# A change to a kernel

A Trainium2 kernel in raw Bass. Each change is traced through the code before it is run; then its result is given, and at the end why.

## The inputs

From the reference program:

~~~python
kernel_name = 'mk_dlrm_tower_d1_rec_r8_f5af3c'
~~~

The reference program's inputs, by name, type and shape:

~~~text
dense_ctx: float32 [2048, 16]
ids: int32 [2048, 27]
tbl_0: float32 [1000, 128]
tbl_1: float32 [1250, 128]
tbl_2: float32 [1000, 128]
tbl_3: float32 [1000, 128]
tbl_4: float32 [1250, 128]
tbl_5: float32 [1250, 128]
tbl_6: float32 [125000, 128]
tbl_7: float32 [12500, 128]
tbl_8: float32 [1250, 128]
tbl_9: float32 [12500, 128]
tbl_10: float32 [1250, 128]
tbl_11: float32 [1250, 128]
tbl_12: float32 [1250, 128]
tbl_13: float32 [1250, 128]
tbl_14: float32 [1250, 128]
tbl_15: float32 [12500, 128]
tbl_16: float32 [1000, 128]
tbl_17: float32 [12500, 128]
tbl_18: float32 [1000, 128]
tbl_19: float32 [12500, 128]
tbl_20: float32 [1000, 128]
tbl_21: float32 [1250, 128]
tbl_22: float32 [12500, 128]
tbl_23: float32 [1000, 128]
tbl_24: float32 [1000, 128]
tbl_25: float32 [1000, 128]
tbl_26: float32 [1000, 128]
W_top1: float32 [367, 512]
b_top1: float32 [512]
W_top2: float32 [512, 256]
b_top2: float32 [256]
W_top3: float32 [256, 1]
~~~

## The kernel

This version passes the check below.

~~~python
from contextlib import ExitStack
import numpy as np
import concourse.bass as bass
from concourse import mybir
F32 = mybir.dt.float32
F32R = mybir.dt.float32r
I32 = mybir.dt.int32
ALU = mybir.AluOpType
ACT = mybir.ActivationFunctionType
P = 128
B, NF, D, CTX = 2048, 27, 128, 16
H1, H2 = 512, 256
TILES = 2
PAIRS = B // (TILES * P)
W = TILES * P
SIZES = [1000, 1250, 1000, 1000, 1250, 1250, 125000, 12500, 1250, 12500, 1250, 1250, 1250, 1250,
         1250, 12500, 1000, 12500, 1000, 12500, 1000, 1250, 12500, 1000, 1000, 1000, 1000]
MM_ROWS, CH = 1000, 8
MP = MM_ROWS // CH
NM = 8
MM_TABLES = [f for f in range(NF) if SIZES[f] == MM_ROWS][:NM]
GATHERED = [f for f in range(NF) if f not in MM_TABLES]
NG = len(GATHERED)
SLOTS = GATHERED + MM_TABLES
PARTS = 2
STAGES = 4
OH = 4
LOOK_TABLES, TR_TABLES = 2, 4
TR = [range(a, min(a + TR_TABLES, NG)) for a in range(0, NG, TR_TABLES)]
NT = len(TR)
LATE = range(NM - TR_TABLES, NM)
class Jobs:
    def __init__(self, look, look_by_dve, tr):
        self.look, self.tr, self.all = look, tr, look + TILES * tr
        self.bank = [k % 2 for k in range(look)] + TILES * list(range(tr))
        self.by_dve = look_by_dve + TILES * [k % 2 for k in range(tr)]
    def after_tile(self, t):
        return range(self.look + (t + 1) * self.tr)
EVERY = Jobs(NM // LOOK_TABLES, [0, 1, 0, 0], NT)
FINAL = Jobs((NM - len(LATE)) // LOOK_TABLES, [0, 1], NT + 1)
DVE_JOBS = sum(EVERY.by_dve)
ACT_JOBS = EVERY.all - DVE_JOBS
Q, G = 4, 32
GS = 8
STEPS = G // GS
SHIFTS, RUN = NF // 2, 9
PAIRS_CH = SHIFTS * RUN
KCH = NF // RUN
CTX_CH = [P - PAIRS_CH, CTX - (P - PAIRS_CH), 0]
K1 = [PAIRS_CH + n for n in CTX_CH]
JEXT = NF + SHIFTS
SLOT = 32
MLP_JOBS = 6
BANKS = 2
N1, N2 = H1 // P, H2 // P
LAST_LAYERS = [("z", 0), ("h1", 0), ("z", 1), ("h2", 0), ("h1", 1), ("y", 0), ("h2", 1), ("y", 1)]
def first_layer_rows():
    rows = np.zeros((P, KCH), np.int32)
    for c in range(KCH):
        for s in range(1, SHIFTS + 1):
            for r in range(RUN):
                i = c * RUN + r
                a, b = sorted((SLOTS[i], SLOTS[(i + s) % NF]))
                rows[(s - 1) * RUN + r, c] = b * (b - 1) // 2 + a
        for k in range(CTX_CH[c]):
            rows[PAIRS_CH + k, c] = NF * (NF - 1) // 2 + sum(CTX_CH[:c]) + k
    return rows
def dlrm_tower(nc, ids, ids_mm, w1_rows, ident_in, dense_ctx, tables, W1, b1, W2, b2, W3, out):
    with ExitStack() as ctx:
        def sb(name, shape, dt):
            return ctx.enter_context(nc.sbuf_tensor(name, shape, dt))
        def ps(name, shape):
            return ctx.enter_context(nc.psum_tensor(name, shape, F32))
        def sem(name):
            return ctx.enter_context(nc.semaphore(name))
        def sb_view(tile, first, dims, start=0, count=P):
            full = tile[:]
            pitch = full.ap[0][0]
            return bass.AP(full.tensor, start * pitch + first, [[pitch, count], *dims])
        ident = sb("ident", [P, P], F32)
        row_of = sb("row_of", [P, CH], F32)
        row_of_i = sb("row_of_i", [P, CH], I32)
        w1_idx = sb("w1_idx", [P, KCH], I32)
        w1_sb = sb("w1_sb", [P, KCH, H1], F32)
        w2_sb = sb("w2_sb", [P, N1, H2], F32)
        w3_sb = sb("w3_sb", [P, N2], F32)
        b1_sb = sb("b1_sb", [P, N1], F32)
        b2_sb = sb("b2_sb", [P, N2], F32)
        parts = sb("parts", [P, NM, PARTS, CH * D], F32R)
        idx = sb("idx", [P, TILES, NF], I32)
        rows = sb("rows", [P, TILES, NG, D], F32)
        late_rows = sb("late_rows", [P, TILES, len(LATE), D], F32)
        ids_b = sb("ids_b", [P, NM, W], I32)
        ids_f = sb("ids_f", [P, NM, W], F32)
        onehot = sb("onehot", [P, OH, CH, W], F32R)
        embT = sb("embT", [P, TILES, P, SLOT], F32)
        blocks = sb("blocks", [P, TILES, NF, G], F32)
        turned = sb("turned", [P, TILES, JEXT * 32], F32)
        z = sb("z", [P, TILES, KCH, P], F32)
        zT = sb("zT", [P, KCH, W], F32)
        h1 = sb("h1", [P, N1, W], F32)
        h2 = sb("h2", [P, N2, W], F32)
        y = sb("y", [1, W], F32)
        stage = [turned[:, t, 0:CH * D] for t in range(TILES)] + [
            sb_view(h1, 0, [[1, CH * D]]), sb_view(blocks, 0, [[1, CH * D]])]
        emb_ps = [ps(f"emb_ps{k}", [P, 512]) for k in range(2)]
        gram_ps = [ps(f"gram_ps{k}", [P, 2, 512]) for k in range(2)]
        mlp_ps = [ps(f"mlp_ps{k}", [P, 512]) for k in range(2)]
        s_const = sem("s_const")
        s_w1idx = sem("s_w1idx")
        s_w1 = sem("s_w1")
        s_stage = [sem(f"s_stage{k}") for k in range(STAGES)]
        s_high = sem("s_high")
        s_low = sem("s_low")
        s_rowi = sem("s_rowi")
        s_row = sem("s_row")
        s_pad = sem("s_pad")
        s_idx = [sem(f"s_idx{t}") for t in range(TILES)]
        s_idsb = sem("s_idsb")
        s_ids_a = sem("s_ids_a")
        s_conv_a = sem("s_conv_a")
        s_ctx = sem("s_ctx")
        s_rows = [[sem(f"s_rows{t}_{k}") for k in range(NT)] for t in range(TILES)]
        s_late = [sem(f"s_late{t}") for t in range(TILES)]
        pool_waited = sem("pool_waited")
        sp_waited = sem("sp_waited")
        s_ids = sem("s_ids")
        s_onehot = sem("s_onehot")
        emb_filled = sem("emb_filled")
        emb_act = sem("emb_act")
        emb_dve = sem("emb_dve")
        gram_filled = sem("gram_filled")
        gram_dve = sem("gram_dve")
        gram_act = sem("gram_act")
        s_turned = sem("s_turned")
        s_ext = sem("s_ext")
        s_z = sem("s_z")
        mlp_filled = sem("mlp_filled")
        mlp_moved = sem("mlp_moved")
        s_out = sem("s_out")
        def past(eng, s, value):
            if not (isinstance(value, int) and value <= 0):
                eng.wait_ge(s, value)
        def sweep(eng, body):
            body(0, True, False)
            with eng.Fori(1, PAIRS - 1) as p:
                body(p, False, False)
            body(PAIRS - 1, False, True)
        def emb_bank(jobs, job):
            bank = jobs.bank[job]
            return emb_ps[bank][:] if bank < 2 else gram_ps[bank // 2 - 1][:, bank % 2, :]
        def wait_moved(eng, p, jobs, job):
            by_dve = sum(jobs.by_dve[:job + 1])
            if jobs.by_dve[job]:
                eng.wait_ge(emb_dve, p * DVE_JOBS + by_dve)
            else:
                eng.wait_ge(emb_act, p * ACT_JOBS + job + 1 - by_dve)
        def lookup_views(k):
            return (sb_view(embT, NG + LOOK_TABLES * k, [[1, LOOK_TABLES], [SLOT, W]]),
                    emb_ps[k % 2][:].rearrange("d (f b) -> d f b", f=LOOK_TABLES))
        def row_views(jobs, t, k):
            n, slot = (len(TR[k]), TR[k][0]) if k < NT else (len(LATE), NG + LATE[0])
            return (sb_view(embT, t * P * SLOT + slot, [[1, n], [SLOT, P]]),
                    emb_bank(jobs, jobs.look + t * jobs.tr + k)[:, 0:n * P].rearrange("d (f b) -> d f b", f=n))
        def block_views(t, s, q):
            src = gram_ps[s % 2][q * 32:(q + 1) * 32, :, 0:4 * Q * NF].rearrange("i h (g c) -> i h g c", g=4)
            return (sb_view(blocks, t * NF * G + GS * s, [[4, 2], [1, 4], [G, NF]], q * 32, 32),
                    src[:, :, :, q * NF:(q + 1) * NF])
        block = ctx.enter_context(nc.Block())
        @block.sync
        def _(sp):
            def load_ids(p):
                src = ids_mm[:, bass.ts(p, W)]
                sp.dma_start(ids_b[:], src.partition_broadcast(P)).then_inc(s_idsb, 16)
            def load_first_ids(a, b, landed):
                sp.dma_start(ids_b[:, a:b, :], ids_mm[a:b, 0:W].partition_broadcast(P)).then_inc(landed, 16)
            def load_idx(p, t):
                sp.dma_start(idx[:, t, :], ids[bass.ts(p * TILES + t, P), :]).then_inc(s_idx[t], 16)
            def load_table(k):
                src = tables[MM_TABLES[k]].rearrange("(p c) d -> p (c d)", c=CH)
                sp.dma_start(stage[k % STAGES][0:MP, :], src).then_inc(s_stage[k % STAGES], 16)
            def store_y(p):
                sp.dma_start(out[bass.ts(p, W), :].rearrange("n o -> o n"), y[:]).then_inc(s_out, 16)
            sp.sem_inc(s_out, 16)
            load_idx(0, 0)
            load_idx(0, 1)
            load_first_ids(0, 2, s_ids_a)
            load_table(0)
            load_table(1)
            load_first_ids(2, NM, s_idsb)
            load_table(2)
            load_table(3)
            sp.dma_start(ident[:], ident_in).then_inc(s_const, 16)
            sp.dma_start(w1_idx[:], w1_rows).then_inc(s_w1idx, 16)
            sp.dma_start(w2_sb[:], W2.rearrange("(k p) n -> p k n", p=P)).then_inc(s_const, 16)
            with nc.allow_non_contiguous_dma(reason="short vectors, once"):
                sp.dma_start(w3_sb[:], W3.rearrange("(k p) n -> p (k n)", p=P)).then_inc(s_const, 16)
                sp.dma_start(b1_sb[:], b1.rearrange("(k p) -> p k", p=P)).then_inc(s_const, 16)
                sp.dma_start(b2_sb[:], b2.rearrange("(k p) -> p k", p=P)).then_inc(s_const, 16)
            for k in range(STAGES, NM):
                sp.wait_ge(s_high, k - STAGES + 1)
                sp.wait_ge(s_low, k - STAGES + 1)
                load_table(k)
            def body(p, first, last):
                if not last:
                    sp.wait_ge(s_ids, p + 1)
                    load_ids(p + 1)
                if first:
                    sp.wait_ge(s_pad, 1)
                past(sp, mlp_filled, (p - 1) * MLP_JOBS + TILES)
                src = dense_ctx[bass.ts(p, W), :].rearrange("(t p) c -> p t c", p=P)
                for c in range(KCH):
                    if CTX_CH[c]:
                        at = sum(CTX_CH[:c])
                        sp.dma_start(z[:, :, c, PAIRS_CH:PAIRS_CH + CTX_CH[c]], src[:, :, at:at + CTX_CH[c]]
                                     ).then_inc(s_ctx, 16)
                if not last:
                    for t in range(TILES):
                        for k in range(NT):
                            sp.wait_ge(s_rows[t][k], (p + 1) * 16 * len(TR[k]))
                            sp.sem_inc(sp_waited, 1)
                        load_idx(p + 1, t)
                if not first:
                    sp.wait_ge(mlp_moved, BANKS + p * MLP_JOBS)
                    store_y(p - 1)
            sweep(sp, body)
            sp.wait_ge(mlp_moved, BANKS + (PAIRS - 1) * MLP_JOBS + len(LAST_LAYERS))
            store_y(PAIRS - 1)
            sp.wait_ge(s_out, (PAIRS + 1) * 16)
        @block.gpsimd
        def _(pool):
            pool.iota(row_of_i[:], [[1, CH]], base=0, channel_multiplier=CH).then_inc(s_rowi, 1)
            def load_w1():
                pool.wait_ge(s_w1idx, 16)
                for c in range(KCH):
                    n = K1[c]
                    pool.indirect_dma_start(w1_sb[0:n, c, :], None, W1,
                                            bass.IndirectOffsetOnAxis(w1_idx[0:n, c:c + 1], 0)
                                            ).then_inc(s_w1, 16)
            def body(p, first, last):
                for t in range(TILES):
                    pool.wait_ge(s_idx[t], (p + 1) * 16)
                    for k in range(NT):
                        past(pool, emb_filled, (p - 1) * EVERY.all + EVERY.look + t * NT + k + 1)
                        pool.sem_inc(pool_waited, 1)
                        for n in TR[k]:
                            f = GATHERED[n]
                            pool.indirect_dma_start(rows[:, t, n, :], None, tables[f],
                                                    bass.IndirectOffsetOnAxis(idx[:, t, f:f + 1], 0)
                                                    ).then_inc(s_rows[t][k], 16)
                    if last:
                        for n, f in enumerate(LATE):
                            g = MM_TABLES[f]
                            pool.indirect_dma_start(late_rows[:, t, n, :], None, tables[g],
                                                    bass.IndirectOffsetOnAxis(idx[:, t, g:g + 1], 0)
                                                    ).then_inc(s_late[t], 16)
                if first:
                    load_w1()
            sweep(pool, body)
        @block.scalar
        def _(act):
            def split_high(k):
                act.wait_ge(s_stage[k % STAGES], 16 * (k // STAGES + 1))
                nc.scalar.activation(parts[0:MP, k, 0, :], stage[k % STAGES][0:MP, :], ACT.Copy).then_inc(s_high, 1)
            def move_lookup(p, k):
                act.wait_ge(emb_filled, p * EVERY.all + k + 1)
                nc.scalar.activation(*lookup_views(k), ACT.Copy).then_inc(emb_act, 1)
            def move_rows(p, jobs, t, k):
                act.wait_ge(emb_filled, p * EVERY.all + jobs.look + t * jobs.tr + k + 1)
                nc.scalar.activation(*row_views(jobs, t, k), ACT.Copy).then_inc(emb_act, 1)
            def move_z(p, t):
                act.wait_ge(mlp_filled, p * MLP_JOBS + t + 1)
                nc.scalar.activation(zT[:, :, t * P:(t + 1) * P],
                                     mlp_ps[t][:, 0:KCH * P].rearrange("k (c b) -> k c b", c=KCH),
                                     ACT.Copy).then_inc(mlp_moved, 1)
            def bias_relu(dst, bias, p, job, ns):
                act.wait_ge(mlp_filled, p * MLP_JOBS + job + 1)
                for m, n in enumerate(ns):
                    last = nc.scalar.activation(dst[:, n, :], mlp_ps[job % 2][:, m * W:(m + 1) * W], ACT.Relu,
                                                bias=bias[:, n:n + 1])
                last.then_inc(mlp_moved, 1)
            def move_y(p):
                act.wait_ge(mlp_filled, (p + 1) * MLP_JOBS)
                act.wait_ge(s_out, (p + 1) * 16)
                nc.scalar.activation(y[:], mlp_ps[1][0:1, 0:W], ACT.Copy).then_inc(mlp_moved, 1)
            def keep_blocks(p, t, s):
                step = t * STEPS + s
                act.wait_ge(gram_filled, p * TILES * STEPS + step + 1)
                past(act, s_turned, (p - 1) * TILES + t + 1)
                for q in range(Q):
                    last = nc.scalar.activation(*block_views(t, s, q), ACT.Copy)
                last.then_inc(gram_act, 1)
            def last_layers(kind, t):
                job = LAST_LAYERS.index((kind, t))
                act.wait_ge(mlp_filled, (PAIRS - 1) * MLP_JOBS + job + 1)
                src, cols = mlp_ps[job % 2], bass.ts(t, P)
                if kind == "z":
                    done = nc.scalar.activation(zT[:, :, cols], src[:, 0:KCH * P].rearrange("k (c b) -> k c b", c=KCH),
                                                ACT.Copy)
                elif kind == "y":
                    if t == 0:
                        act.wait_ge(s_out, PAIRS * 16)
                    done = nc.scalar.activation(y[:, cols], src[0:1, 0:P], ACT.Copy)
                else:
                    dst, bias, count = (h1, b1_sb, N1) if kind == "h1" else (h2, b2_sb, N2)
                    for n in range(count):
                        done = nc.scalar.activation(dst[:, n, cols], src[:, bass.ts(n, P)], ACT.Relu,
                                                    bias=bias[:, n:n + 1])
                done.then_inc(mlp_moved, 1)
            def layers(p, step):
                if step == 0:
                    move_z(p, 1)
                elif step == 1:
                    act.wait_ge(s_const, 16 * 5)
                    bias_relu(h1, b1_sb, p, 2, (0, 1))
                    bias_relu(h1, b1_sb, p, 3, (2, 3))
                elif step == 2:
                    bias_relu(h2, b2_sb, p, 4, (0, 1))
                else:
                    move_y(p)
            act.sem_inc(mlp_moved, BANKS)
            for k in range(NM):
                split_high(k)
            def body(p, first, last):
                jobs = FINAL if last else EVERY
                for k in range(EVERY.look):
                    if k < jobs.look and not jobs.by_dve[k]:
                        move_lookup(p, k)
                    if not first and k < 2:
                        layers(p - 1, k)
                for t in range(TILES):
                    for k in range(jobs.tr):
                        if not jobs.by_dve[jobs.look + t * jobs.tr + k]:
                            move_rows(p, jobs, t, k)
                    if not first:
                        layers(p - 1, 2 + t)
                    for s in range(1, STEPS, 2):
                        if last and t and s == STEPS - 1:
                            last_layers("z", 0)
                        keep_blocks(p, t, s)
                if not last:
                    move_z(p, 0)
            sweep(act, body)
            for kind, t in LAST_LAYERS[1:]:
                last_layers(kind, t)
        @block.vector
        def _(dve):
            def split_low(k):
                dve.wait_ge(s_stage[k % STAGES], 16 * (k // STAGES + 1))
                dve.wait_ge(s_high, k + 1)
                nc.vector.tensor_tensor(parts[0:MP, k, 1, :], stage[k % STAGES][0:MP, :],
                                        parts[0:MP, k, 0, :].bitcast(F32), ALU.subtract).then_inc(s_low, 1)
            def convert_ids(p):
                dve.wait_ge(s_idsb, (p + 1) * 16)
                past(dve, s_onehot, p * NM)
                nc.vector.tensor_copy(ids_f[:], ids_b[:]).then_inc(s_ids, 1)
                dve.wait_ge(s_ids, p + 1)
            def make_onehot(p, k):
                if k >= OH:
                    dve.wait_ge(emb_filled, p * EVERY.all + (k - OH) // LOOK_TABLES + 1)
                else:
                    past(dve, emb_filled, (p - 1) * EVERY.all + (k + NM - OH) // LOOK_TABLES + 1)
                for c in range(CH):
                    last = nc.vector.tensor_scalar(onehot[:, k % OH, c, :], ids_f[:, k, :], row_of[:, c:c + 1], None,
                                                   ALU.is_equal)
                last.then_inc(s_onehot, 1)
            def move_lookup(p, k):
                dve.wait_ge(emb_filled, p * EVERY.all + k + 1)
                nc.vector.tensor_copy(*lookup_views(k)).then_inc(emb_dve, 1)
            def move_rows(p, jobs, t, k):
                dve.wait_ge(emb_filled, p * EVERY.all + jobs.look + t * jobs.tr + k + 1)
                nc.vector.tensor_copy(*row_views(jobs, t, k)).then_inc(emb_dve, 1)
            def keep_blocks(p, t, s):
                step = t * STEPS + s
                dve.wait_ge(gram_filled, p * TILES * STEPS + step + 1)
                for q in range(Q):
                    last = nc.vector.tensor_copy(*block_views(t, s, q))
                last.then_inc(gram_dve, 1)
            def turn(p, t):
                dve.wait_ge(gram_dve, (p * TILES + t + 1) * (STEPS // 2))
                dve.wait_ge(gram_act, (p * TILES + t + 1) * (STEPS // 2))
                past(dve, s_z, (p - 1) * TILES + t + 1)
                nc.vector.transpose(turned[:, t, 0:NF * G], blocks[:, t, :, :].rearrange("p j g -> p (j g)")
                                    ).then_inc(s_turned, 1)
                dve.wait_ge(s_turned, p * TILES + t + 1)
                nc.vector.tensor_copy(turned[:, t, NF * 32:], turned[:, t, 0:SHIFTS * 32]).then_inc(s_ext, 1)
                dve.wait_ge(s_ext, p * TILES + t + 1)
                past(dve, mlp_filled, (p - 1) * MLP_JOBS + t + 1)
                src = sb_view(turned, t * JEXT * 32 + 32, [[33 * RUN, KCH], [32, SHIFTS], [33, RUN]])
                dst = z[:, t, :, 0:PAIRS_CH].rearrange("b c (s r) -> b c s r", r=RUN)
                nc.vector.tensor_copy(dst, src).then_inc(s_z, 1)
            dve.memset(z[:, :, 1:, PAIRS_CH:], 0.0).then_inc(s_pad, 1)
            dve.wait_ge(s_rowi, 1)
            nc.vector.tensor_copy(row_of[:], row_of_i[:]).then_inc(s_row, 1)
            dve.wait_ge(s_ids_a, 16)
            nc.vector.tensor_copy(ids_f[:, 0:2, :], ids_b[:, 0:2, :]).then_inc(s_conv_a, 1)
            dve.wait_ge(s_row, 1)
            dve.wait_ge(s_conv_a, 1)
            make_onehot(0, 0)
            split_low(0)
            make_onehot(0, 1)
            split_low(1)
            dve.wait_ge(s_idsb, 16)
            nc.vector.tensor_copy(ids_f[:, 2:, :], ids_b[:, 2:, :]).then_inc(s_ids, 1)
            dve.wait_ge(s_ids, 1)
            for k in range(2, NM, 2):
                for f in (k, k + 1):
                    if f >= OH:
                        split_low(f)
                        make_onehot(0, f)
                    else:
                        make_onehot(0, f)
                        split_low(f)
            dve.memset(embT[:, :, :, NF:], 0.0).then_inc(s_pad, 1)
            dve.wait_ge(s_low, NM)
            def body(p, first, last):
                jobs = FINAL if last else EVERY
                for k in range(EVERY.look):
                    if k < jobs.look and jobs.by_dve[k]:
                        move_lookup(p, k)
                    if last:
                        continue
                    if not first and (k + 1) * LOOK_TABLES <= NM - OH:
                        for f in range(k * LOOK_TABLES, (k + 1) * LOOK_TABLES):
                            make_onehot(p, OH + f)
                    if k == 1:
                        convert_ids(p + 1)
                    if k == 2:
                        make_onehot(p + 1, 0)
                        make_onehot(p + 1, 1)
                for t in range(TILES):
                    for k in range(jobs.tr):
                        if jobs.by_dve[jobs.look + t * jobs.tr + k]:
                            move_rows(p, jobs, t, k)
                    if t:
                        turn(p, 0)
                    for s in range(0, STEPS, 2):
                        keep_blocks(p, t, s)
                        if s == 0 and not last:
                            make_onehot(p + 1, OH // 2 + t)
                turn(p, 1)
            sweep(dve, body)
        @block.tensor
        def _(pe):
            def bank_free(p, jobs, job):
                bank = jobs.bank[job]
                if bank >= 2:
                    t = (job - jobs.look) // jobs.tr
                    past(pe, (gram_dve, gram_act)[bank // 2 - 1], (p * TILES + t) * (STEPS // 2))
                    return
                before = [j for j in range(job) if jobs.bank[j] == bank]
                if before:
                    wait_moved(pe, p, jobs, before[-1])
                elif not (isinstance(p, int) and p == 0):
                    wait_moved(pe, p - 1, EVERY, max(j for j in range(EVERY.all) if EVERY.bank[j] == bank))
            def lookup(p, k):
                bank_free(p, EVERY, k)
                for m in range(LOOK_TABLES):
                    f = k * LOOK_TABLES + m
                    pe.wait_ge(s_onehot, p * NM + f + 1)
                    if isinstance(p, int) and p == 0:
                        pe.wait_ge(s_low, f + 1)
                    for c in range(CH):
                        for part in range(PARTS):
                            last = nc.tensor.matmul(emb_ps[k % 2][:, m * W:(m + 1) * W],
                                                    parts[0:MP, f, part, c * D:(c + 1) * D],
                                                    onehot[0:MP, f % OH, c, :],
                                                    start=(c == 0 and part == 0),
                                                    stop=(c == CH - 1 and part == PARTS - 1))
                last.then_inc(emb_filled, 1)
            def transpose_rows(p, jobs, t, k):
                job = jobs.look + t * jobs.tr + k
                bank_free(p, jobs, job)
                if k < NT:
                    pe.wait_ge(s_rows[t][k], (p + 1) * 16 * len(TR[k]))
                    gathered = [rows[:, t, n, :] for n in TR[k]]
                else:
                    pe.wait_ge(s_late[t], 16 * len(LATE))
                    gathered = [late_rows[:, t, n, :] for n in range(len(LATE))]
                for m, table_rows in enumerate(gathered):
                    done = nc.tensor.transpose(emb_bank(jobs, job)[:, m * P:(m + 1) * P], table_rows, ident[:])
                done.then_inc(emb_filled, 1)
            def gram(p, t, s):
                step = t * STEPS + s
                past(pe, (gram_dve, gram_act)[s % 2], p * (TILES * STEPS // 2) + step // 2)
                for g in range(GS):
                    four = embT[:, t, (GS * s + g) * Q:(GS * s + g + 1) * Q, :]
                    last = nc.tensor.matmul(gram_ps[s % 2][:, g // 4, (g % 4) * Q * NF:(g % 4 + 1) * Q * NF],
                                            four.rearrange("d q f -> d (q f)"), four[:, :, 0:NF],
                                            start=True, stop=True)
                last.then_inc(gram_filled, 1)
            def transpose_z(p, t):
                pe.wait_ge(s_z, p * TILES + t + 1)
                pe.wait_ge(s_ctx, (p + 1) * 16 * sum(n > 0 for n in CTX_CH))
                pe.wait_ge(mlp_moved, p * MLP_JOBS + t + 1)
                for c in range(KCH):
                    last = nc.tensor.transpose(mlp_ps[t][:, c * P:(c + 1) * P], z[:, t, c, :], ident[:])
                last.then_inc(mlp_filled, 1)
            def layers(p, step):
                base = p * MLP_JOBS
                if step == 0:
                    transpose_z(p, 1)
                elif step == 1:
                    pe.wait_ge(s_w1, 16 * KCH)
                    pe.wait_ge(s_const, 16 * 5)
                    for job in (2, 3):
                        pe.wait_ge(mlp_moved, BANKS + base + 2)
                        for m in range(2):
                            n = 2 * (job - 2) + m
                            for c in range(KCH):
                                last = nc.tensor.matmul(mlp_ps[job % 2][:, m * W:(m + 1) * W],
                                                        w1_sb[0:K1[c], c, n * P:(n + 1) * P], zT[0:K1[c], c, :],
                                                        start=(c == 0), stop=(c == KCH - 1))
                        last.then_inc(mlp_filled, 1)
                elif step == 2:
                    pe.wait_ge(mlp_moved, BANKS + base + 4)
                    for m in range(N2):
                        for n in range(N1):
                            last = nc.tensor.matmul(mlp_ps[0][:, m * W:(m + 1) * W],
                                                    w2_sb[:, n, m * P:(m + 1) * P], h1[:, n, :],
                                                    start=(n == 0), stop=(n == N1 - 1))
                    last.then_inc(mlp_filled, 1)
                else:
                    pe.wait_ge(mlp_moved, BANKS + base + 5)
                    for m in range(N2):
                        last = nc.tensor.matmul(mlp_ps[1][0:1, 0:W], w3_sb[:, m:m + 1], h2[:, m, :],
                                                start=(m == 0), stop=(m == N2 - 1))
                    last.then_inc(mlp_filled, 1)
            def last_layers(kind, t):
                job, cols = LAST_LAYERS.index((kind, t)), bass.ts(t, P)
                dst = mlp_ps[job % 2]
                source = {"h1": "z", "h2": "h1", "y": "h2"}.get(kind)
                before = max(job - BANKS, LAST_LAYERS.index((source, t)) if source else job - BANKS)
                pe.wait_ge(mlp_moved, BANKS + (PAIRS - 1) * MLP_JOBS + before + 1)
                if kind == "z":
                    pe.wait_ge(s_z, (PAIRS - 1) * TILES + t + 1)
                    if t == 0:
                        pe.wait_ge(s_ctx, PAIRS * 16 * sum(n > 0 for n in CTX_CH))
                    for c in range(KCH):
                        done = nc.tensor.transpose(dst[:, c * P:(c + 1) * P], z[:, t, c, :], ident[:])
                elif kind == "h1":
                    for n in range(N1):
                        for c in range(KCH):
                            done = nc.tensor.matmul(dst[:, bass.ts(n, P)], w1_sb[0:K1[c], c, n * P:(n + 1) * P],
                                                    zT[0:K1[c], c, cols], start=(c == 0), stop=(c == KCH - 1))
                elif kind == "h2":
                    for m in range(N2):
                        for n in range(N1):
                            done = nc.tensor.matmul(dst[:, bass.ts(m, P)], w2_sb[:, n, m * P:(m + 1) * P],
                                                    h1[:, n, cols], start=(n == 0), stop=(n == N1 - 1))
                else:
                    for m in range(N2):
                        done = nc.tensor.matmul(dst[0:1, 0:P], w3_sb[:, m:m + 1], h2[:, m, cols],
                                                start=(m == 0), stop=(m == N2 - 1))
                done.then_inc(mlp_filled, 1)
            def body(p, first, last):
                jobs = FINAL if last else EVERY
                for k in range(EVERY.look):
                    if k < jobs.look:
                        lookup(p, k)
                    if not first and k < 2:
                        layers(p - 1, k)
                if first:
                    pe.wait_ge(s_const, 16 * 5)
                    pe.wait_ge(s_pad, 2)
                for t in range(TILES):
                    for k in range(jobs.tr):
                        transpose_rows(p, jobs, t, k)
                    if not first:
                        layers(p - 1, 2 + t)
                    wait_moved(pe, p, jobs, max(j for j in jobs.after_tile(t) if jobs.by_dve[j]))
                    wait_moved(pe, p, jobs, max(j for j in jobs.after_tile(t) if not jobs.by_dve[j]))
                    for s in range(STEPS):
                        if last and t and s == STEPS - 1:
                            last_layers("z", 0)
                        gram(p, t, s)
                if not last:
                    transpose_z(p, 0)
            sweep(pe, body)
            for kind, t in LAST_LAYERS[1:]:
                last_layers(kind, t)
def kernel(**inputs):
    import concourse.bacc as bacc
    from concourse.bass_utils import run_bass_kernel_spmd
    nc = bacc.Bacc("TRN2", target_bir_lowering=False, num_devices=1)
    arrays = {}
    def give(name, a):
        a = np.ascontiguousarray(a)
        arrays[name] = a
        return nc.dram_tensor(name, a.shape, mybir.dt.from_np(a.dtype), kind="ExternalInput").ap()
    ids_in = np.asarray(inputs["ids"]).reshape(B // P, Q, G, NF).transpose(0, 2, 1, 3).reshape(B, NF)
    ids = give("in_ids", ids_in)
    ids_mm = give("in_ids_mm", ids_in[:, MM_TABLES].T)
    w1_rows = give("in_w1_rows", first_layer_rows())
    ident = give("in_ident", np.eye(P, dtype=np.float32))
    dense_ctx = give("in_dense_ctx", inputs["dense_ctx"])
    tables = [give(f"in_tbl_{f}", inputs[f"tbl_{f}"]) for f in range(NF)]
    W1, b1, W2, b2, W3 = (give(f"in_{n}", inputs[n]) for n in ("W_top1", "b_top1", "W_top2", "b_top2", "W_top3"))
    out = nc.dram_tensor("out", (B, 1), F32, kind="ExternalOutput").ap()
    dlrm_tower(nc, ids, ids_mm, w1_rows, ident, dense_ctx, tables, W1, b1, W2, b2, W3, out)
    r = run_bass_kernel_spmd(nc, [arrays], core_ids=[0])
    return r.results[0]["out"]
~~~

## The check

Each version is built for the chip and then run in the instruction-level simulator with its race detector on. The run must end, and the outputs must be finite and agree with the reference within bounds. A version can fail by a data race, a semaphore race, a deadlock, NaN or inf, wrong values, a read of memory that it has not written, or a refusal by the build. The simulator fills memory that was never written with NaN and refuses most reads of bytes that still belong to an earlier tile.

## Change 1, to the kernel above

~~~diff
--- before.py
+++ after.py
@@ -36,6 +36,7 @@
         self.by_dve = look_by_dve + TILES * [k % 2 for k in range(tr)]
     def after_tile(self, t):
         return range(self.look + (t + 1) * self.tr)
+ACT_ONEHOTS = (5, 7)
 EVERY = Jobs(NM // LOOK_TABLES, [0, 1, 0, 0], NT)
 FINAL = Jobs((NM - len(LATE)) // LOOK_TABLES, [0, 1], NT + 1)
 DVE_JOBS = sum(EVERY.by_dve)
@@ -126,6 +127,8 @@
         sp_waited = sem("sp_waited")
         s_ids = sem("s_ids")
         s_onehot = sem("s_onehot")
+        s_away = sem("s_away")
+        onehot_act = sem("onehot_act")
         emb_filled = sem("emb_filled")
         emb_act = sem("emb_act")
         emb_dve = sem("emb_dve")
@@ -262,6 +265,16 @@
             def split_high(k):
                 act.wait_ge(s_stage[k % STAGES], 16 * (k // STAGES + 1))
                 nc.scalar.activation(parts[0:MP, k, 0, :], stage[k % STAGES][0:MP, :], ACT.Copy).then_inc(s_high, 1)
+            def make_onehot(f):
+                act.wait_ge(s_row, 1)
+                act.wait_ge(s_ids, 1)
+                act.wait_ge(emb_filled, (f - OH) // LOOK_TABLES + 1)
+                for c in range(CH):
+                    nc.scalar.activation(onehot[:, f % OH, c, :], ids_f[:, f, :], ACT.Abs,
+                                         bias=row_of[:, c:c + 1], scale=-1.0).then_inc(s_away, 1)
+                act.wait_ge(s_away, CH * (ACT_ONEHOTS.index(f) + 1))
+                nc.scalar.activation(onehot[:, f % OH], onehot[:, f % OH].bitcast(F32), ACT.Relu,
+                                     bias=1.0, scale=-1.0).then_inc(onehot_act, 1)
             def move_lookup(p, k):
                 act.wait_ge(emb_filled, p * EVERY.all + k + 1)
                 nc.scalar.activation(*lookup_views(k), ACT.Copy).then_inc(emb_act, 1)
@@ -320,7 +333,11 @@
                     move_y(p)
             act.sem_inc(mlp_moved, BANKS)
             for k in range(NM):
+                if k - 1 in ACT_ONEHOTS:
+                    make_onehot(k - 1)
                 split_high(k)
+            if NM - 1 in ACT_ONEHOTS:
+                make_onehot(NM - 1)
             def body(p, first, last):
                 jobs = FINAL if last else EVERY
                 for k in range(EVERY.look):
@@ -392,6 +409,7 @@
             dve.memset(z[:, :, 1:, PAIRS_CH:], 0.0).then_inc(s_pad, 1)
             dve.wait_ge(s_rowi, 1)
             nc.vector.tensor_copy(row_of[:], row_of_i[:]).then_inc(s_row, 1)
+            dve.memset(embT[:, :, :, NF:], 0.0).then_inc(s_pad, 1)
             dve.wait_ge(s_ids_a, 16)
             nc.vector.tensor_copy(ids_f[:, 0:2, :], ids_b[:, 0:2, :]).then_inc(s_conv_a, 1)
             dve.wait_ge(s_row, 1)
@@ -403,15 +421,15 @@
             dve.wait_ge(s_idsb, 16)
             nc.vector.tensor_copy(ids_f[:, 2:, :], ids_b[:, 2:, :]).then_inc(s_ids, 1)
             dve.wait_ge(s_ids, 1)
-            for k in range(2, NM, 2):
-                for f in (k, k + 1):
-                    if f >= OH:
-                        split_low(f)
-                        make_onehot(0, f)
-                    else:
-                        make_onehot(0, f)
-                        split_low(f)
-            dve.memset(embT[:, :, :, NF:], 0.0).then_inc(s_pad, 1)
+            for k in range(2, NM):
+                if k >= OH:
+                    split_low(k)
+                if k not in ACT_ONEHOTS:
+                    make_onehot(0, k)
+                if k < OH:
+                    split_low(k)
+            dve.wait_ge(onehot_act, len(ACT_ONEHOTS))
+            dve.sem_inc(s_onehot, len(ACT_ONEHOTS))
             dve.wait_ge(s_low, NM)
             def body(p, first, last):
                 jobs = FINAL if last else EVERY
@@ -457,9 +475,14 @@
                 bank_free(p, EVERY, k)
                 for m in range(LOOK_TABLES):
                     f = k * LOOK_TABLES + m
-                    pe.wait_ge(s_onehot, p * NM + f + 1)
                     if isinstance(p, int) and p == 0:
+                        if f in ACT_ONEHOTS:
+                            pe.wait_ge(onehot_act, ACT_ONEHOTS.index(f) + 1)
+                        else:
+                            pe.wait_ge(s_onehot, sum(k not in ACT_ONEHOTS for k in range(f + 1)))
                         pe.wait_ge(s_low, f + 1)
+                    else:
+                        pe.wait_ge(s_onehot, p * NM + f + 1)
                     for c in range(CH):
                         for part in range(PARTS):
                             last = nc.tensor.matmul(emb_ps[k % 2][:, m * W:(m + 1) * W],
~~~

### Trace

1. The diff, hunk by hunk.
- `ACT_ONEHOTS = (5, 7)`: a new constant.
- New semaphores `s_away` and `onehot_act`.
- ACT `make_onehot(f)`: reads `ids_f` and `row_of`, writes `onehot` slots 5%4=1 and 7%4=3, and touches `s_row`, `s_ids`, `emb_filled`, `s_away`, `onehot_act`.
- ACT prologue order: high0..high5, oh5, high6, high7, oh7.
- DVE: the `embT[..., NF:]` memset (`s_pad`) moves earlier.
- DVE prologue: one-hots 5 and 7 are dropped; a wait on `onehot_act` and `dve.sem_inc(s_onehot, 2)` are added.
- PE `lookup` at p=0: new wait values on `s_onehot` and `onehot_act`.

2. Queue orders for p=0. `sweep` calls `body(0, True, False)` with an int, so the new PE branch is taken.
- DVE: oh0, low0, oh1, low1, ids copy, oh2, low2, oh3, low3, low4, oh4, low5, low6, oh6, low7, wait `onehot_act>=2`, `sem_inc`, wait `s_low>=8`.
- PE lookup 0 (f=0,1): `s_onehot` 1 and 2, `s_low` 1 and 2.
- Lookup 1 (f=2,3): `s_onehot` 3 and 4.
- Lookup 2: f=4 needs `s_onehot>=5`; f=5 needs `onehot_act>=1` and `s_low>=6`.
- Lookup 3: f=6 needs `s_onehot>=6` (tables 0,1,2,3,4,6); f=7 needs `onehot_act>=2` and `s_low>=8`.
Each count matches its producer's order.

3. What else does PE wait for before lookups 2 and 3? `lookup` begins with `bank_free(p, EVERY, k)`, and `EVERY.bank` starts 0,1,0,1 with `by_dve` = [0,1,0,0].
- Job 2: before=[0], job 0 is moved by ACT, so `emb_act >= 1`. This comes from ACT's `move_lookup(0,0)`, the first instruction of ACT's body, after oh7.
- Job 3: before=[1], moved by DVE, so `emb_dve >= 1`. This comes from DVE's `move_lookup(0,1)` in its body, after the prologue.
The prologue of ACT may therefore depend only on lookups 0 and 1, that is `emb_filled <= 2`, and the prologue of DVE on nothing from lookup 3 on.

4. Do they stay within that?
- ACT oh5 waits `emb_filled >= (5-4)//2+1 = 1`.
- ACT oh7 waits `emb_filled >= (7-4)//2+1 = 2`.
- DVE oh4 waits for 1 and oh6 for 2.
All four are met by lookups 0 and 1, which have no `bank_free` wait at p=0.

5. Is there a cycle through the staging buffers? Lookup 0 needs oh0, oh1, low0 and low1; the lows need high0 and high1, which come first on ACT. Lookup 1 needs oh2, oh3, low2 and low3, all ahead of low4 on DVE; high2 and high3 are ahead of oh5 on ACT.
- SP loads table k≥4 after `s_high` and `s_low` reach k-3. Table 4 needs 1, table 5 needs 2, table 6 needs 3 and table 7 needs 4, all reachable from tables 0..3.
- oh5 needs `s_ids>=1`, from the DVE copy after low1, whose load `load_first_ids(2, NM, s_idsb)` is issued before SP's waits.
- After oh5 come high6 and high7, so low6 and low7 proceed. oh7 runs after lookup 1, `onehot_act` reaches 2 and DVE passes its wait.
- DVE's `s_low>=8` is met by its own low7.
ACT then enters its body, `emb_act` reaches 1 and lookup 2 runs; DVE's `move_lookup(0,1)` releases lookup 3. The chain has no loop.

6. Overwriting `onehot` from ACT. Slot 1 was written by DVE's oh1 and read by lookup 0, which waited `s_onehot>=2`. `emb_filled` is attached to that lookup's last matmul. The Trainium skill, "TensorE: Matmul & The Clock Gate", states that matmuls complete in program order, so `emb_filled>=1` covers all its reads. Slot 3 follows the same chain through lookup 1 and `emb_filled>=2`.
Within ACT, the eight Abs instructions write disjoint `c` slices and each increments `s_away`. The Relu reads them after `s_away >= 8` for f=5 and `>= 16` for f=7. PE reads after `onehot_act`.
The next writers are DVE's. `make_onehot(1,1)` waits `emb_filled >= (1+4)//2+1 = 3`, which is lookup 2, itself behind `onehot_act>=1`. `make_onehot(1,3)` waits for 4. Both also stand behind DVE's `onehot_act>=2` wait.

7. Reads of `row_of` and `ids_f` on ACT. `s_row>=1` follows the `row_of` copy, and `s_ids>=1` follows the copy into `ids_f[:, 2:, :]`, which holds tables 5 and 7. Could `s_ids>=1` be blurred by the second increment? That comes from `convert_ids(1)`, after DVE's `onehot_act>=2` wait, and thus after both ACT waits. The same wait orders the overwrite of `ids_f`: the Relu that increments `onehot_act` waited `s_away>=16`, the completion of every Abs.

8. The increment `dve.sem_inc(s_onehot, 2)`. Could it land before oh6 completes and satisfy PE's waits for 5 or 6 falsely? The Trainium skill, "PSUM — Partial Sum Buffer", warns that a sequencer increment waits only for dispatch of earlier instructions. Between oh6 and the increment stand low7 and the `onehot_act>=2` wait. That wait traces back to lookup 1 (`s_onehot>=4`) and to high7, whose table load needed `s_low>=4`. Neither implies completion of oh4 or oh6.
- low7's own waits (`s_stage[3]`, `s_high>=8`) do not involve DVE progress past low3.
- `dve.wait_ge(s_low, NM)`, which would follow completion of low7, stands after the `sem_inc`, not before it.
So no wait orders the +2 after the increments of oh4 and oh6.

9. Following that to the waits. With oh6 dispatched but unfinished, `s_onehot` stands at 5, and the +2 makes it 7. PE's wait `s_onehot>=6` for f=6 sits inside lookup 3, behind `emb_dve>=1`. That comes from DVE's `move_lookup(0,1)`, issued after `s_low>=8`, so by then a later DVE instruction has completed, and the data of oh6 is practically safe.
The wait `s_onehot>=5` for f=4 sits in lookup 2, behind `emb_act>=1` only. That count comes from ACT after oh7 and has no link to oh4 or to the `sem_inc`. The value 5 can be reached by oh4's completion or, from 4, by the +2. In time, four engine instructions groups (low5, low6, oh6, low7) lie between the two, and the DVE queue is a FIFO of depth 8 while low5, low6 and the eight of oh6 are ten instructions, so oh4 has left the queue. The formal order rests on whether same-engine increments count as ordered; the Trainium skill does not say how the detector treats this. PE's wait for 5 is also unordered with the +2, but equally with oh6's ordinary +1.

10. Later counts. After the prologue `s_onehot` = 6+2 = 8 = NM, so `convert_ids(1)` waits for 8. For p=1, f=0 PE waits for 9, p=4 waits 33..40, and p=7 waits 57..60 with two lookups. All are as the DVE increments supply.

11. Values and operands. Abs gives |row − id| and Relu gives max(0, 1 − |row − id|), which is 1 on a match and 0 otherwise. Ids are below 1000 and rows below 1024, exact in fp32 and in an 11-bit rounded format. The bias is a [128,1] fp32 SBUF pointer, and ACT writes F32R from an F32 input in the same form as `split_high`. The immediate `bias=1.0` is allowed by the ISA. Whether the builder accepts it is not in the printed lines.

12. The moved memset writes `embT` slots 27..31, which nothing else writes and which no `stage` view aliases (`turned`, `h1`, `blocks`). The two memsets now stand close together, but the `z` memset is first on the same engine, and SP's wait for `s_pad>=1` follows `s_ids>=1`. PE waits for 2.

13. Weighing. No deadlock, data race or wrong value follows from the lines. The riskiest new access is ACT's write to slots 1 and 3, closed by `act.wait_ge(emb_filled, ...)` and `onehot_act`. The open point is the sequencer increment of step 8, a possible semaphore race; it comes from the engine that makes every other `s_onehot` increment, in queue order. A pass is forecast, with that race as the main alternative.

Verdict before the run: it passes the check (chance of passing: 62 in 100).

### Result

The version failed with a semaphore race.

~~~text
SemaphoreRace: PE (I-1450) waits for semaphore $133 s_onehot >= 5, which can be met by DVE (I-1025) (incremented it to 5) and also by DVE (I-1045) (incremented it to 8): on hardware the wait may pass after either.
~~~

## Trying a fix

Step 8 found this fault: I-1045 is `dve.sem_inc(s_onehot, len(ACT_ONEHOTS))`, reaching 8, and nothing orders it after I-1025, the fifth count, on which PE's I-1450 waits. The repair tried here makes DVE await all six of its own one-hot counts before adding the two.

~~~diff
--- before.py
+++ after.py
@@ -430,4 +430,5 @@
                     split_low(k)
             dve.wait_ge(onehot_act, len(ACT_ONEHOTS))
+            dve.wait_ge(s_onehot, NM - len(ACT_ONEHOTS))
             dve.sem_inc(s_onehot, len(ACT_ONEHOTS))
             dve.wait_ge(s_low, NM)
~~~

The +2 now follows the completed counts 1 to 6, so neither PE's wait for 5 nor its wait for 6 can be met by it early. The new wait for 6 is fed by DVE's own earlier one-hots, which need only lookups 0 and 1, so no cycle arises. The total stays 8. The remaining risk is a second race that the first message hid, around `s_ids`, `s_away` or the ACT one-hots; the printed waits appear to cover those. Chance of passing: 90 in 100.

The patched version passed the check.

The run confirms that ordering `dve.sem_inc` after the one-hot counts removes the reported race and that no second fault shows in this check; the patched version was not run on a chip. It cures the fault. No part of the change is given up. Moving the `sem_inc` behind `dve.wait_ge(s_low, NM)` would likely serve too.

## Why change 1 failed

An increment that a wait did not count but that can also meet it is safe only when ordered after the wait or after the increments counted, or when the waiting engine has already waited for something that shows those complete; the PSUM page cited in step 8 ties a sequencer increment to dispatch alone. The original had only `then_inc` on DVE instructions.

Harm on a chip is not settled and not run: eleven DVE instructions lie between the two increments against a queue of depth 8, but no wait ties the +2 to that completion.

The trace in hindsight. Step 8 reached the cause. Step 9 named the very wait, then discounted it: "also unordered with the +2, but equally with oh6's ordinary +1". The two are not alike: oh6's increment is a `then_inc` on a later instruction of the same FIFO engine, while the +2 is a sequencer operation outside that order. Step 13 repeated the error with "in queue order", taking issue order for completion order, against the page that step 8 had cited.

The queue-depth argument concerned timing, whereas the check fails a wait that two unordered increments can meet. The sum 4+2 ≥ 5 was already enough to forecast a semaphore race.

Step 11's "11-bit rounded format" rests on no printed line. Steps 3 to 5, on progress, and step 10, on the later counts, hold in the patched version too.

To carry over. When a change adds a bare `sem_inc` to a semaphore otherwise counted by `then_inc`, find the lowest value that the waits ahead of it guarantee. Then look at every wait on that semaphore for more than that value which does not count the bare increment. Each that the bare increment could also meet is a semaphore race unless that increment is ordered after the wait or after the increments that the wait counts, or the waiting engine has already waited for something that shows those complete (as PE has with `emb_dve>=1` before its wait for 6), however many instructions lie between.
